# A change to a kernel

A Trainium2 kernel in Tile. Each change is traced through the code before it is run; then its result is given, and at the end why.

## The inputs

From the reference program:

~~~python
kernel_name = 'mk_gnn_resnorm_d1_gnn_r8_4b4870'
~~~

The reference program's inputs, by name, type and shape:

~~~text
x: float32 [6250, 128]
src: int32 [200000]
dst: int32 [200000]
edge_type_32: int32 [200000]
node_type_16: int32 [6250]
L0_gnn_Wk: float32 [2, 16, 128, 128]
L0_gnn_Wq: float32 [2, 16, 128, 128]
L0_gnn_Wv: float32 [2, 16, 128, 128]
L0_gnn_Wa: float32 [2, 16, 128, 128]
L0_gnn_Watt: float32 [2, 8, 32, 16, 16]
L0_gnn_Wmsg: float32 [2, 8, 32, 16, 16]
L0_gnn_pri: float32 [2, 8, 32]
L0_gnn_skip: float32 [2, 16]
L0_gnn_ln_g: float32 [2, 128]
L0_gnn_ln_b: float32 [2, 128]
L0_gnn_ff_w: float32 [128, 128]
L0_gnn_ff_b: float32 [128]
~~~

## The kernel

This version passes the check below. Parts that the changes do not touch are left out, as marked.

~~~python
import math
from contextlib import ExitStack
import concourse.bass as bass
import concourse.tile as tile
from concourse import mybir
from concourse.bass import ds
from concourse.masks import make_identity
from concourse._compat import with_exitstack
F32 = mybir.dt.float32
BF16 = mybir.dt.bfloat16
I32 = mybir.dt.int32
AF = mybir.ActivationFunctionType
ALU = mybir.AluOpType
AX = mybir.AxisListType
P = 128
CH = 16
ROUND = 16
RING = 64
BINS = 64
NBLK = 512
GT = 4
FAR = float(1 << 21)
NEG = -1e30
HUGE = 3e38
# ... lines 25 to 32 stand in the diff
    for s in range(int(4 * lam) + 64):
        below += p
        tail.append(n * (1.0 - below))
        p *= lam / (s + 1)
    out = []
    for t in range(tiles):
        allowed = max(0.02, t * P - 2.0 * math.sqrt(t * P))
        out.append(max(4, next(s for s, x in enumerate(tail) if x <= allowed)))
    return out
@with_exitstack
def gnn_kernel(ctx: ExitStack, tc: tile.TileContext, x, src, dst, etype, ntype, Wk, Wq, Wv, Wa,
               Watt, Wmsg, pri, skip, ln_g, ln_b, ff_w, ff_b, out):
    nc = tc.nc
    N, D = x.shape
    E = src.shape[0]
    L, NT = Wk.shape[:2]
    H, RT, HS = Watt.shape[1:4]
    NTILE = -(-N // P)
    NP = NTILE * P
    KB = NBLK // P
    BL = -(-E // NBLK)
    EC = KB * BL
    EP = P * EC
    ELAST = E - (P - 1) * EC
# ... lines 57 to 63 stand in the diff
    assert max(profile) + 1 <= RING
    NODST = BINS * P - 1
    dram = ctx.enter_context(tc.tile_pool(name="dram", bufs=1, space=bass.MemoryType.DRAM))
    const = ctx.enter_context(tc.tile_pool(name="const", bufs=1))
    def dtile(name, shape, dt=F32):
        return dram.tile(shape, dt, tag=name, name=name)
    tables = [dtile(f"table{i}", [ROWS, ROW]) for i in range(L)]
    qrows = dtile("qrows", [NP, P])
    hid = dtile("hid", [NP, P])
    xperm = dtile("xperm", [NP, P])
    tyrow = dtile("tyrow", [NP])
    states = [dtile(f"state{i}", [NP, 2 * H + P]) for i in range(L)]
    recs = dtile("recs", [NP, 4], I32)
    over = dtile("over", [NP, 2], I32)
# ... lines 78 to 81 left out
    ident = ctile("ident", [P, P])
    make_identity(nc, ident)
    eps = ctile("eps", [P, 1])
    nc.vector.memset(eps, EPS)
    init = ctile("init", [P, 2 * H + P])
    nc.vector.memset(init, 0.0)
    nc.vector.memset(init[:, 0:H], MINIT)
    for state in states:
        nc.sync.dma_start(
            out=state.rearrange("(t p) c -> p t c", p=P),
            in_=init[:, None, :].to_broadcast([P, NTILE, 2 * H + P]),
        )
    def rows_bc(name, ap):
        t = ctile(name, [P, ap.shape[-1]])
        nc.sync.dma_start(out=t, in_=ap[None, :].to_broadcast([P, ap.shape[-1]]))
        return t
    idx_all = ctile("idx_all", [P, SLOTS], I32)
    pen_all = ctile("pen_all", [P, SLOTS], BF16)
    rec = ctile("rec", [P, NTILE, 4], I32)
    alpha = [ctile(f"al{i}", [P, NTILE]) for i in range(L)]
    beta = [ctile(f"be{i}", [P, NTILE]) for i in range(L)]
    n_over = ctile("n_over", [1, 1], I32)
    keep = ExitStack()
    kp = keep.enter_context(tc.tile_pool(name="keep", bufs=1, side="right"))
    bounds = kp.tile([P, KB], F32, tag="bounds", name="bounds")
    prep = ExitStack()
    pp = prep.enter_context(tc.tile_pool(name="prep", bufs=1, side="right"))
# ... lines 109 to 118 left out
    before = pp.tile([P, 1], I32, tag="before")
    nc.vector.memset(before, -1)
    nc.sync.dma_start(out=before[1:P], in_=bass.AP(tensor=dst.tensor, offset=dst.offset + EC - 1,
                                                  ap=[[EC, P - 1], [1, 1]]))
    comb = pp.tile([P, EC], I32, tag="comb")
    nc.vector.scalar_tensor_tensor(comb, src_i, float(RT), typ_i, op0=ALU.mult, op1=ALU.add)
    dst_f = pp.tile([P, EC + 1], F32, tag="dst_f")
    nc.vector.tensor_copy(dst_f[:, 1:], dst_i)
    nc.vector.tensor_copy(dst_f[:, 0:1], before)
# ... lines 128 to 135 left out
    with tc.tile_pool(name="prep_ps", bufs=1, space=bass.MemoryType.PSUM) as pps:
# ... lines 137 to 139 left out
        nc.vector.tensor_reduce(bad, tmp, axis=AX.X, op=ALU.add)
# ... lines 141 to 146 left out
    with tc.If(unsorted > 0):
        sort_edges(tc, ident, dst_i, comb, dsort, csort, EC, NTILE, N, EP)
# ... lines 149 to 152 left out
    wp = ctx.enter_context(tc.tile_pool(name="wp", bufs=1))
    ap = ctx.enter_context(tc.tile_pool(name="ap", bufs=2))
    def bank(i):
        return ps.tile([P, GT * P], F32, tag=f"b{i}", name=f"b{i}")
    def load_typed(name, w, bufs=1):
        t = wp.tile([P, NT, P], F32, tag=name, name=name, bufs=bufs)
        nc.sync.dma_start(out=t, in_=w.rearrange("t d o -> d t o"))
        return t
    pp = keep.enter_context(tc.tile_pool(name="prep2", bufs=1, side="right"))
# ... lines 162 to 171 left out
    for t0 in range(0, NC1, CB):
# ... lines 173 to 182 left out
    blk = pp.tile([P, NC1], F32, tag="blk")
# ... lines 184 to 188 left out
    for t0 in range(0, NC1, CB):
        n = min(CB, NC1 - t0)
        part = sp.tile([P, CB, BL], I32, tag="part", name="part")
        for t in range(n):
            nc.gpsimd.indirect_dma_start(
                out=part[:, t], out_offset=None, in_=dsort,
                in_offset=bass.IndirectOffsetOnAxis(ap=blk_i[:, t0 + t : t0 + t + 1], axis=0),
                bounds_check=NBLK - 1, oob_is_err=False)
# ... lines 197 to 199 left out
    nc.vector.scalar_tensor_tensor(begin, blk, float(BL), begin, op0=ALU.mult, op1=ALU.add)
# ... lines 201 to 235 left out
    for c0 in range(0, BT, 448):
        for lhs, to in ((ones_b, total), (upper, ahead)):
# ... lines 238 to 253 left out
        tc.declare_no_dep(s.ins, group="recs", reason="every node has a position of its own")
# ... lines 255 to 257 left out
    pp = stage.enter_context(tc.tile_pool(name="slots", bufs=1, side="right"))
# ... lines 259 to 261 left out
    slot = pp.tile([P, RING], F32, tag="slot")
    nc.gpsimd.iota(slot, pattern=[[1, RING]], base=0, channel_multiplier=0, allow_small_or_imprecise_dtypes=True)
    empty = pp.tile([P, SLOTS], F32, tag="empty")
    for t in range(NTILE):
        span = slice(offset[t], offset[t] + profile[t])
        nc.gpsimd.indirect_dma_start(
            out=idx_all[:, span], out_offset=None, in_=csort,
            in_offset=bass.IndirectOffsetOnAxis(ap=rec[:, t, 0:1], axis=1),
            bounds_check=EP - 1, oob_is_err=False)
        nc.vector.tensor_scalar(empty[:, span], slot[:, : profile[t]], deg_p[:, t : t + 1], None, op0=ALU.is_ge)
    nc.vector.tensor_scalar(pen_all, empty, -HUGE, HUGE, op0=ALU.mult, op1=ALU.add)
    nc.vector.scalar_tensor_tensor(pen_all, empty, NEG, pen_all, op0=ALU.mult, op1=ALU.add)
# ... lines 274 to 290 left out
    for g in GROUPS:
        n = len(g)
        diag = pp.tile([P, GT, P], BF16, tag="diag", name="diag", bufs=2)
        nc.vector.tensor_tensor(diag[:, :n], ident[:, None, :].to_broadcast([P, n, P]),
                                ty[:, g[0] : g[0] + n, None].to_broadcast([P, n, P]), op=ALU.mult)
        row_ps = bank(2)
        nc.tensor.matmul(row_ps[0:1, : n * P], ones_b[:, 0:1], diag[:, :n].rearrange("p j m -> p (j m)"),
                         start=True, stop=True)
        row = pp.tile([1, GT * P], F32, tag="row", name="row", bufs=2)
        nc.scalar.copy(row[:, : n * P], row_ps[0:1, : n * P])
        nc.sync.dma_start(out=tyrow[g[0] * P : (g[0] + n) * P][None, :], in_=row[:, : n * P])
    kinds = pp.tile([P, NT], F32, tag="kinds")
    nc.gpsimd.iota(kinds, pattern=[[1, NT]], base=0, channel_multiplier=0, allow_small_or_imprecise_dtypes=True)
    one_of = pp.tile([P, NTILE, NT], F32, tag="one_of")
    nc.vector.tensor_tensor(one_of, ty[:, :, None].to_broadcast([P, NTILE, NT]),
                            kinds[:, None, :].to_broadcast([P, NTILE, NT]), op=ALU.is_equal)
    for i in range(L):
        sk = pp.tile([P, NT], F32, tag="sk", name=f"sk{i}")
        nc.sync.dma_start(out=sk, in_=skip[i][None, :].to_broadcast([P, NT]))
        pick = pp.tile([P, NTILE, NT], F32, tag="pick", name=f"pick{i}")
        nc.vector.tensor_tensor(pick, one_of, sk[:, None, :].to_broadcast([P, NTILE, NT]), op=ALU.mult)
        nc.vector.tensor_reduce(alpha[i], pick, axis=AX.X, op=ALU.add)
# ... lines 313 to 315 left out
        nc.vector.tensor_scalar(beta[i], alpha[i], -1.0, 1.0, op0=ALU.mult, op1=ALU.add)
        nc.vector.tensor_scalar(alpha[i], alpha[i], 0.5, None, op0=ALU.mult)
    for g in GROUPS:
        n = len(g)
        xg = pp.tile([P, GT, P], F32, tag="xg", name="xg", bufs=2)
        if g[-1] == NTILE - 1:
            nc.vector.memset(xg, 0.0)
        for j, t in enumerate(g):
            nc.gpsimd.indirect_dma_start(
                out=xg[:, j], out_offset=None, in_=x,
                in_offset=bass.IndirectOffsetOnAxis(ap=rec[:, t, 2:3], axis=0),
                bounds_check=N - 1, oob_is_err=False)
        nc.sync.dma_start(out=xperm[g[0] * P : (g[0] + n) * P].rearrange("(j p) d -> p j d", p=P), in_=xg[:, :n])
    g_bc = [rows_bc(f"g{i}", ln_g[i]) for i in range(L)]
    b_bc = [rows_bc(f"b{i}", ln_b[i]) for i in range(L)]
# ... lines 331 to 333 left out
    def load_nodes(pool, n0, n):
        t = pool.tile([P, GT, P], F32, tag="rows", name="rows")
        full = min(n, (N - n0) // P)
        if full < n:
            nc.vector.memset(t, 0.0)
        if full:
            nc.sync.dma_start(out=t[:, :full], in_=x[n0 : n0 + full * P].rearrange("(j p) d -> p j d", p=P))
        if full < n:
            left = N - n0 - full * P
            nc.sync.dma_start(out=t[:left, full], in_=x[n0 + full * P : N])
        return t
    def load_group(pool, tag, ap, t0, n):
        t = pool.tile([P, GT, P], F32, tag=tag, name=tag)
        nc.sync.dma_start(out=t[:, :n], in_=ap[t0 * P : (t0 + n) * P].rearrange("(j p) d -> p j d", p=P))
        return t
    def load_types(n0, n, by_position):
        tf = ap.tile([P, GT * P], F32, tag="types", name="types")
        if by_position:
            nc.sync.dma_start(out=tf[:, :n], in_=tyrow[ds(n0, n)][None, :].to_broadcast([P, n]))
            return tf
        ti = ap.tile([P, GT * P], I32, tag="types_i", name="types_i", bufs=1)
        valid = min(n, N - n0)
        if valid < n:
            nc.vector.memset(ti, -1)
        nc.sync.dma_start(out=ti[:, :valid], in_=ntype[n0 : n0 + valid][None, :].to_broadcast([P, valid]))
        nc.vector.tensor_copy(tf[:, :n], ti[:, :n])
        return tf
    def load_blocks(name, w):
        wide = 2 if ROWT else H
        t = wp.tile([P, RT, wide * HS], F32, tag=name, name=name)
        nc.vector.memset(t, 0.0)
        for h in range(H):
            c = h % wide * HS
            nc.sync.dma_start(out=t[h * HS : (h + 1) * HS, :, c : c + HS], in_=w[h].rearrange("t d o -> d t o"))
        return t
    def load_project(layer):
        w = {"k": load_typed("wk", Wk[layer]), "v": load_typed("wv", Wv[layer])}
        bk = load_blocks("bk", Watt[layer])
        bv = load_blocks("bv", Wmsg[layer])
        pr = wp.tile([P, RT], F32, tag="pr", name="pr")
        for h in range(H):
            nc.sync.dma_start(out=pr[h * HS : (h + 1) * HS], in_=pri[layer, h][None, :].to_broadcast([HS, RT]))
# ... lines 376 to 408 stand in the diff
        for t0 in range(0, RT, per):
            for half, (c, blk) in enumerate((("k", bk), ("v", bv))):
                for g in range(P // width):
                    rows = slice(g * width, (g + 1) * width)
                    evacuations[0] += 1
                    tab = bank(banks[evacuations[0] % len(banks)])
                    nc.tensor.matmul(tab, cT[c][rows, nodes], blk[rows, t0 : t0 + per].rearrange("p t o -> p (t o)"),
                                     start=True, stop=True)
                    c0 = half * P + g * width
                    to = st[:, t0 : t0 + per, c0 : c0 + width]
                    if both and evacuations[0] % 16 in (1, 3, 6, 8, 10, 13, 15):
                        nc.vector.tensor_copy(to, tab.rearrange("p (t o) -> p t o", o=width))
                    else:
# ... lines 422 to 428 stand in the diff
    w, bk, bv = load_project(0)
    for t0 in range(0, NTILE, GT):
# ... lines 431 to 442 stand in the diff
    keep.close()
    rp = ctx.enter_context(tc.tile_pool(name="ring", bufs=1, side="right"))
    ring = rp.tile([P, RING, ROW], F32, tag="ring", name="ring")
    nc.vector.memset(ring, 0.0)
    low = rp.tile([P, NTILE, 2], I32, tag="low", name="low")
    bp = ctx.enter_context(tc.tile_pool(name="bp", bufs=2))
    def gather(layer, idx, s, place):
        nc.gpsimd.indirect_dma_start(
            out=ring[:, place], out_offset=None, in_=tables[layer],
            in_offset=bass.IndirectOffsetOnAxis(ap=idx[:, s : s + 1], axis=0),
# ... lines 453 to 526 stand in the diff
        with tc.For_i(0, rounds, 1):
            nc.sync.dma_start(out=over.rearrange("(t p) c -> p t c", p=P), in_=low)
            with tc.For_i(0, NP, P) as n0:
                lo = bp.tile([P, 2], I32, tag="lo", name="lo")
                nc.sync.dma_start(out=lo, in_=over[ds(n0, P)])
                wi = bp.tile([P, ROUND], I32, tag="wi", name="wi")
                nc.vector.memset(wi, 0)
                nc.gpsimd.indirect_dma_start(
                    out=wi, out_offset=None, in_=csort,
                    in_offset=bass.IndirectOffsetOnAxis(ap=lo[:, 0:1], axis=1), bounds_check=EP - 1, oob_is_err=False)
                lo_f = bp.tile([P, 1], F32, tag="lo_f", name="lo_f")
                nc.vector.tensor_copy(lo_f, lo[:, 1:2])
                no = bp.tile([P, ROUND], F32, tag="no", name="no")
                nc.gpsimd.iota(no, pattern=[[1, ROUND]], base=0, channel_multiplier=0,
                               allow_small_or_imprecise_dtypes=True)
                nc.vector.tensor_scalar(no, no, lo_f, None, op0=ALU.is_ge)
                limit = bp.tile([P, ROUND], F32, tag="limit", name="limit")
                nc.vector.tensor_scalar(limit, no, -HUGE, HUGE, op0=ALU.mult, op1=ALU.add)
                nc.vector.scalar_tensor_tensor(no, no, NEG, limit, op0=ALU.mult, op1=ALU.add)
# ... lines 546 to 552 stand in the diff
                for i in range(ROUND):
# ... lines 554 to 661 stand in the diff
        while a < b:
            m = min(b - a, CH, RING - a % RING)
# ... lines 664 to 712 stand in the diff
            tc.tile_pool(name="cnt_ps", bufs=1, space=bass.MemoryType.PSUM) as cps:
        def tl(name, cols, dt=F32):
            return cp.tile([P, cols], dt, tag=name, name=name)
        lanes = tl("lanes", P)
        nc.gpsimd.iota(lanes, pattern=[[1, P]], base=0, channel_multiplier=0,
                       allow_small_or_imprecise_dtypes=True)
        part = tl("part", 1)
        nc.gpsimd.iota(part, pattern=[[1, 1]], base=0, channel_multiplier=1,
                       allow_small_or_imprecise_dtypes=True)
        lower = tl("lower", P)
        nc.vector.tensor_scalar(lower, lanes, part, None, op0=ALU.is_lt)
# ... lines 724 to 727 left out
        rank = tl("rank", EC)
        seen = tl("seen", NTILE)
        nc.vector.memset(seen, 0.0)
        def split(c):
# ... lines 732 to 744 left out
            nc.vector.tensor_scalar(oh_lo, lanes, lo, None, op0=ALU.is_equal)
            oh_hi = tl("oh_hi", NTILE)
            nc.vector.tensor_scalar(oh_hi, lanes[:, :NTILE], hi, None, op0=ALU.is_equal)
            return d_f, oh_lo, oh_hi
        def look_up(oh_lo, oh_hi, values, to):
            t_ps = cps.tile([P, P], F32, tag="t_ps", name="t_ps")
            nc.tensor.transpose(t_ps, oh_lo, ident)
            oh_t = tl("oh_t", P)
            nc.vector.tensor_copy(oh_t, t_ps)
# ... lines 754 to 756 left out
            nc.vector.tensor_tensor(picked, s_ps, oh_hi, op=ALU.mult)
            nc.vector.tensor_reduce(to, picked, axis=AX.X, op=ALU.add)
        with tc.For_i(0, EC, 1) as c:
            d_f, oh_lo, oh_hi = split(c)
            d_ps = cps.tile([P, P], F32, tag="d_ps", name="d_ps")
            nc.tensor.transpose(d_ps, d_f.to_broadcast([P, P]), ident)
            same = tl("same", P)
            nc.vector.scalar_tensor_tensor(same, d_ps, d_f, lower, op0=ALU.is_equal, op1=ALU.mult)
            r0 = tl("r0", 1)
            nc.vector.tensor_reduce(r0, same, axis=AX.X, op=ALU.add)
# ... lines 767 to 769 left out
            nc.vector.tensor_copy(rank[:, ds(c, 1)], r1)
# ... lines 771 to 773 left out
        sums = tl("sums", NTILE)
        sum_ps = cps.tile([P, NTILE], F32, tag="s_ps", name="sum_ps")
        nc.tensor.matmul(sum_ps, ones, seen, start=True, stop=True)
        nc.vector.tensor_copy(sums, sum_ps)
# ... lines 778 to 780 left out
        nc.vector.tensor_tensor_scan(starts, none, sums, 0.0, op0=ALU.add, op1=ALU.add)
        nc.vector.tensor_sub(starts, starts, sums)
# ... lines 783 to 785 left out
        with tc.For_i(0, EC, 1) as c:
            d_f, oh_lo, oh_hi = split(c)
            to = tl("to", 1)
            look_up(oh_lo, oh_hi, starts, to)
            r1 = tl("r1", 1)
            nc.vector.tensor_copy(r1, rank[:, ds(c, 1)])
            nc.vector.tensor_tensor(to, to, r1, op=ALU.add)
            nc.vector.tensor_scalar(r1, d_f, float(N), FAR, op0=ALU.is_ge, op1=ALU.mult)
            to_i = tl("to_i", 1, I32)
            nc.vector.tensor_tensor(to_i, to, r1, op=ALU.add)
            for rows, t in ((dsort, dst_i), (csort, comb)):
# ... lines 797 to 804 left out
def kernel(**inputs):
# ... lines 806 to 812 left out
    for name in _INS:
        a = _np.ascontiguousarray(inputs[name])
        arrays[f"in_{name}_dram"] = a
        args.append(nc.dram_tensor(f"in_{name}_dram", a.shape, _mybir.dt.from_np(a.dtype), kind="ExternalInput").ap())
    args.append(nc.dram_tensor("out_0_dram", inputs["x"].shape, F32, kind="ExternalOutput").ap())
# ... lines 818 to 821 left out
~~~

## The check

Each version is built for the chip and then run in the instruction-level simulator with its race detector on. The run must end, and the outputs must be finite and agree with the reference within bounds. A version can fail by a data race, a semaphore race, a deadlock, NaN or inf, wrong values, a read of memory that it has not written, or a refusal by the build. The simulator fills memory that was never written with NaN and refuses most reads of bytes that still belong to an earlier tile. Tile gives a tile its slot at its first write; tiles of one tag take their slots in the order in which the code first writes them, while other ready work may be reordered; a deadlock over slots is found when the kernel is built.

## Change 1, to the kernel above

~~~diff
--- before.py
+++ after.py
@@ -25,8 +25,73 @@
 MINIT = -1e25
 EPS = 1e-5
 ROWT = True
-STEPS = {("queries", 0): 9, ("queries", 1): 1, ("behind", False): 20, ("tile", False): 8,
-         ("behind", True): 12, ("tile", True): 0}
+XM = 4
+PLAN_US = None
+GATHER_US = 1.31
+HOP_US = 0.12
+class When:
+    def __init__(self):
+        self.us = None
+class Lock:
+    def __init__(self):
+        self.free, self.queue = 0.0, []
+    def take(self):
+        w = When()
+        if self.free is None:
+            self.queue.append(w)
+        else:
+            w.us, self.free = self.free, None
+        return w
+    def give(self, us):
+        if self.queue:
+            self.queue.pop(0).us = us
+        else:
+            self.free = us
+class Plan:
+    def __init__(self, us=0.0):
+        self.free = {e: us for e in ("PE", "DVE", "ACT", "POOL", "SP")}
+        self.threads, self.born = [], 0
+    def spawn(self, steps, rank, us=0.0):
+        self.born += 1
+        t = [rank, self.born, us, steps, None]
+        self.threads.append(t)
+        self.step(t, None)
+    def step(self, t, us):
+        try:
+            t[4] = t[3].send(us)
+        except StopIteration:
+            self.threads.remove(t)
+    def start(self, t):
+        engines, _, needs = t[4]
+        us = t[2]
+        for x in needs:
+            at = x.us if isinstance(x, When) else x
+            if at is None:
+                return None
+            us = max(us, at)
+        names = engines if isinstance(engines, tuple) else (engines,)
+        took = t[4][1] if isinstance(t[4][1], tuple) else (t[4][1],) * len(names)
+        return min((max(us, self.free[e]) + d, max(us, self.free[e]), e) for e, d in zip(names, took))
+    def run(self):
+        while self.threads:
+            best = None
+            for t in self.threads:
+                at = self.start(t)
+                if at is not None:
+                    key = (at[1], t[0], t[1])
+                    if best is None or key < best[0]:
+                        best = (key, t, at)
+            assert best is not None, "the plan is stuck"
+            _, t, (end, _, e) = best
+            self.free[e] = end
+            end += HOP_US
+            self.step(t, (end, e) if isinstance(t[4][0], tuple) else end)
+def dve_us(n):
+    return 0.08 + n / 960
+def act_us(n):
+    return 0.12 + n / 1250
+def pe_us(n):
+    return 0.06 + n / 600
 def slot_profile(n, e, tiles):
     lam = e / n
     p, below, tail = math.exp(-lam), 0.0, []
@@ -57,7 +122,8 @@
     assert D == P and H * HS == P and 0 < ELAST <= EC and NTILE < BINS and GT * P == 512
     ROWS = NP * RT
     ROW = 2 * P
-    GROUPS = [list(range(t, min(t + GT, NTILE))) for t in range(0, NTILE, GT)]
+    cut = [*range(0, NTILE - 5, GT), *range(NTILE - 5, NTILE, 2), NTILE]
+    GROUPS = [list(range(a, b)) for a, b in zip(cut, cut[1:])]
     profile = slot_profile(N, E, NTILE)
     offset = [sum(profile[:t]) for t in range(NTILE)]
     SLOTS = sum(profile)
@@ -376,33 +442,95 @@
         nc.vector.tensor_scalar(pr, pr, float(HS) ** -0.5, None, op0=ALU.mult)
         nc.vector.tensor_tensor(bk, bk, pr[:, :, None].to_broadcast(list(bk.shape)), op=ALU.mult)
         return w, bk, bv
-    def transposed(rows, n):
+    def transposed(rows, n, needs=()):
+        us = yield "PE", 4 * pe_us(P), needs
+        t_ps = bank(4)
+        for j in range(n):
+            nc.tensor.transpose(t_ps[:, j * P : (j + 1) * P], rows[:, j], ident)
+        return t_ps, us
+    def typed(xT, types, M, maps, to, needs):
+        acc, busy, masks = {}, {}, {}
+        def mask(t):
+            us = yield "DVE", dve_us(M), [*needs, busy.get(t - XM, 0.0)]
+            xm = ap.tile([P, GT * P], F32, tag="xm", name="xm", bufs=XM)
+            nc.vector.scalar_tensor_tensor(xm[:, :M], types[:, :M], float(t), xT[:, :M],
+                                           op0=ALU.is_equal, op1=ALU.mult)
+            masks[t] = xm, us
+        yield from mask(0)
+        yield from mask(1)
+        for t in range(NT):
+            xm, us = masks.pop(t)
+            for c, w in maps.items():
+                end = yield "PE", pe_us(M), [us, *needs]
+                if t == 0:
+                    acc[c] = bank(to[c])
+                nc.tensor.matmul(acc[c][:, :M], w[:, t], xm[:, :M], start=(t == 0), stop=(t == NT - 1))
+            busy[t] = end
+            if t + 2 < NT:
+                yield from mask(t + 2)
+        return acc, end
+    def run(steps):
+        try:
+            at = steps.send(None)
+            while True:
+                at = steps.send((0.0, at[0][0]) if isinstance(at[0], tuple) else 0.0)
+        except StopIteration as end:
+            return end.value
+    st = wp.tile([P, RT, ROW], F32, tag="st", name="st")
+    def table_rows(cT, j, bk, bv, banks, needs):
+        nodes = slice(j * P, (j + 1) * P)
+        width = 2 * HS if ROWT else P
+        per = GT * P // width
+        i, last = 0, 0.0
+        for t0 in range(0, RT, per):
+            for half, (c, blk) in enumerate((("k", bk), ("v", bv))):
+                for g in range(P // width):
+                    rows = slice(g * width, (g + 1) * width)
+                    us = yield "PE", 0.32, needs
+                    tab = bank(banks[i % len(banks)])
+                    i += 1
+                    nc.tensor.matmul(tab, cT[c][rows, nodes], blk[rows, t0 : t0 + per].rearrange("p t o -> p (t o)"),
+                                     start=True, stop=True)
+                    c0 = half * P + g * width
+                    to = st[:, t0 : t0 + per, c0 : c0 + width]
+                    us, e = yield ("ACT", "DVE"), (act_us(512), dve_us(512) + 0.3), [us, *needs]
+                    if e == "ACT":
+                        nc.scalar.copy(to, tab.rearrange("p (t o) -> p t o", o=width))
+                    else:
+                        nc.vector.tensor_copy(to, tab.rearrange("p (t o) -> p t o", o=width))
+                    last = max(last, us)
+        return last
+    def columns(acc, c, M, needs=(), tag=None):
+        us = yield "ACT", act_us(M), needs
+        t = ap.tile([P, GT * P], F32, tag=tag or c + "T", name=tag or c + "T", bufs=1)
+        nc.scalar.copy(t[:, :M], acc[c][:, :M])
+        return t, us
+    def transposed0(rows, n):
         t_ps = bank(4)
         for j in range(n):
             nc.tensor.transpose(t_ps[:, j * P : (j + 1) * P], rows[:, j], ident)
         return t_ps
-    def typed(xT, types, M, maps):
+    def typed0(xT, types, M, maps):
         acc = {c: bank("kvq".index(c)) for c in maps}
         for t0 in range(0, NT, 2):
-            xm = ap.tile([P, 2, GT * P], F32, tag="xm", name="xm")
+            xm = [ap.tile([P, GT * P], F32, tag="xm", name="xm", bufs=XM) for i in range(2)]
             for i in range(2):
-                nc.vector.scalar_tensor_tensor(xm[:, i, :M], types[:, :M], float(t0 + i), xT[:, :M],
+                nc.vector.scalar_tensor_tensor(xm[i][:, :M], types[:, :M], float(t0 + i), xT[:, :M],
                                                op0=ALU.is_equal, op1=ALU.mult)
             for i in range(2):
                 for c, w in maps.items():
-                    nc.tensor.matmul(acc[c][:, :M], w[:, t0 + i], xm[:, i, :M],
+                    nc.tensor.matmul(acc[c][:, :M], w[:, t0 + i], xm[i][:, :M],
                                      start=(t0 + i == 0), stop=(t0 + i == NT - 1))
             yield
         return acc
-    def run(steps):
+    def run0(steps):
         while True:
             try:
                 next(steps)
             except StopIteration as end:
                 return end.value
     evacuations = [0]
-    st = wp.tile([P, RT, ROW], F32, tag="st", name="st")
-    def table_rows(cT, j, bk, bv, banks, both):
+    def table_rows0(cT, j, bk, bv, banks, both):
         nodes = slice(j * P, (j + 1) * P)
         width = 2 * HS if ROWT else P
         per = GT * P // width
@@ -422,7 +550,7 @@
                         nc.scalar.copy(to, tab.rearrange("p (t o) -> p t o", o=width))
                     if g % 2:
                         yield
-    def columns(acc, c, M):
+    def columns0(acc, c, M):
         t = ap.tile([P, GT * P], F32, tag=c + "T", name=c + "T", bufs=1)
         nc.scalar.copy(t[:, :M], acc[c][:, :M])
         return t
@@ -431,12 +559,12 @@
         n0, n = t0 * P, min(GT, NTILE - t0)
         rows = load_nodes(ap, n0, n)
         types = load_types(n0, n * P, False)
-        acc = run(typed(transposed(rows, n), types, n * P, w))
-        cT = {c: columns(acc, c, n * P) for c in "kv"}
+        acc = run0(typed0(transposed0(rows, n), types, n * P, w))
+        cT = {c: columns0(acc, c, n * P) for c in "kv"}
         for j in range(n):
             r0 = (n0 + j * P) * RT
             dest = tables[0][r0 : r0 + P * RT].rearrange("(p t) c -> p t c", t=RT)
-            run(table_rows(cT, j, bk, bv, (3, 7, 6, 5, 2), True))
+            run0(table_rows0(cT, j, bk, bv, (3, 7, 6, 5, 2), True))
             for s0 in range(0, RT, 8):
                 nc.sync.dma_start(out=dest[:, s0 : s0 + 8], in_=st[:, s0 : s0 + 8])
     stage.close()
@@ -453,74 +581,78 @@
             bounds_check=ROWS - 1, oob_is_err=False)
     def heads(t):
         return t.rearrange("p (h d) -> p h d", h=H)
-    def attend(layer, pieces, pen, n, q, before, acc, free):
+    def attend(layer, pieces, pen, n, q, before, acc, landed, free, needs):
+        got = yield "SP", 0.4, ()
         state = bp.tile([P, 2 * H + P], F32, tag="state", name="state")
         nc.sync.dma_start(out=state, in_=before)
-        sc = bank(6)[:, : (n + 1) * H].rearrange("p (s h) -> p s h", h=H)
-        s0 = 0
+        got += 2.5
+        s0, sc = 0, None
         for r in pieces:
             m = r.stop - r.start
             kk = ring[:, r, :P]
+            us = yield "DVE", dve_us(m * P), [*landed[s0 : s0 + m], *needs]
+            if sc is None:
+                sc = bank(6)[:, : (n + 1) * H].rearrange("p (s h) -> p s h", h=H)
             nc.vector.tensor_tensor(kk, kk, q[:, None, :].to_broadcast([P, m, P]), op=ALU.mult)
-            yield
+            us = yield "DVE", dve_us(m * P), ()
             nc.vector.tensor_reduce(sc[:, s0 : s0 + m], kk.rearrange("p s (h d) -> p s h d", h=H), axis=AX.X, op=ALU.add)
             s0 += m
-            yield
+        yield "DVE", 4 * dve_us(n * H) + 0.2, [got]
         nc.vector.tensor_tensor(sc[:, :n], sc[:, :n], pen[:, :n, None].to_broadcast([P, n, H]), op=ALU.min)
         nc.vector.tensor_copy(sc[:, n], state[:, :H])
         top = bp.tile([P, H], F32, tag="top", name="top")
         nc.vector.tensor_reduce(top, sc.rearrange("p s h -> p h s"), axis=AX.X, op=ALU.max)
+        us = yield "DVE", 0.0, ()
         nc.vector.tensor_tensor(sc, sc, top[:, None, :].to_broadcast([P, n + 1, H]), op=ALU.subtract)
+        exped = yield "ACT", act_us(n * H) + 1.0, [us]
         nc.scalar.activation(sc, sc, AF.Exp)
-        yield
+        s0 = held = 0
+        sums, left, fresh = None, [], True
         den = bp.tile([P, H], F32, tag="den", name="den")
+        for r in pieces:
+            m = r.stop - r.start
+            vv = ring[:, r, P:]
+            us = yield "DVE", dve_us(m * P), [exped]
+            nc.vector.tensor_tensor(
+                vv.rearrange("p s (h d) -> p s h d", h=H), vv.rearrange("p s (h d) -> p s h d", h=H),
+                sc[:, s0 : s0 + m, :, None].to_broadcast([P, m, H, HS]), op=ALU.mult)
+            left += [slice(c, min(c + GT, r.stop)) for c in range(r.start, r.stop, GT)]
+            if m >= GT or not fresh:
+                left.sort(key=lambda c: c.start - c.stop)
+                summed = yield "PE", sum(pe_us((c.stop - c.start) * P) for c in left), [us]
+                if sums is None:
+                    sums = bank(7)
+                for c in left:
+                    nc.tensor.matmul(sums[:, : (c.stop - c.start) * P], ident, ring[:, c, P:],
+                                     start=fresh, stop=(c is left[-1] and s0 + m == n))
+                    fresh = False
+                left = []
+            s0 += m
+            held += m
+            if not left:
+                free(held, summed)
+                held = 0
+        yield "DVE", dve_us(n * H) + 0.5, [exped]
         nc.vector.tensor_reduce(den, sc[:, :n].rearrange("p s h -> p h s"), axis=AX.X, op=ALU.add)
         nc.vector.tensor_tensor(state[:, H : 2 * H], state[:, H : 2 * H], sc[:, n], op=ALU.mult)
         nc.vector.tensor_tensor(den, den, state[:, H : 2 * H], op=ALU.add)
         nc.vector.tensor_tensor(heads(acc), heads(state[:, 2 * H :]),
                                 sc[:, n, :, None].to_broadcast([P, H, HS]), op=ALU.mult)
-        on_pe = layer == L - 1
+        us = yield "DVE", dve_us(GT * P) + 0.25, [summed]
         add = bp.tile([P, P], F32, tag="add", name="add")
-        sums, left, fresh = bank(7) if on_pe else None, [], True
-        s0 = held = 0
-        for r in pieces:
-            m = r.stop - r.start
-            vv = ring[:, r, P:]
-            nc.vector.tensor_tensor(
-                vv.rearrange("p s (h d) -> p s h d", h=H), vv.rearrange("p s (h d) -> p s h d", h=H),
-                sc[:, s0 : s0 + m, :, None].to_broadcast([P, m, H, HS]), op=ALU.mult)
-            yield
-            if on_pe:
-                left += [slice(c, min(c + GT, r.stop)) for c in range(r.start, r.stop, GT)]
-                if m >= GT or not fresh:
-                    left.sort(key=lambda c: c.start - c.stop)
-                    for c in left:
-                        nc.tensor.matmul(sums[:, : (c.stop - c.start) * P], ident, ring[:, c, P:],
-                                         start=fresh, stop=(c is left[-1] and s0 + m == n))
-                        fresh = False
-                    left = []
-            else:
-                nc.vector.tensor_reduce(add, vv.rearrange("p s c -> p c s"), axis=AX.X, op=ALU.add)
-                nc.vector.tensor_tensor(acc, acc, add, op=ALU.add)
-            s0 += m
-            held += m
-            if not left:
-                free(held)
-                held = 0
-            yield
-        if on_pe:
-            nc.vector.tensor_reduce(add, sums.rearrange("p (j c) -> p c j", j=GT), axis=AX.X, op=ALU.add)
-            nc.vector.tensor_tensor(acc, acc, add, op=ALU.add)
+        nc.vector.tensor_reduce(add, sums.rearrange("p (j c) -> p c j", j=GT), axis=AX.X, op=ALU.add)
+        nc.vector.tensor_tensor(acc, acc, add, op=ALU.add)
         return top, den
-    def query(xT, types, M, wq, n, to):
-        acc = yield from typed(xT, types, M, {"q": wq})
-        qT = columns(acc, "q", M)
-        return q_rows(qT, n, to)
-    def q_rows(qT, n, to):
+    def query(xT, types, M, wq, n, to, needs):
+        acc, us = yield from typed(xT, types, M, {"q": wq}, {"q": to}, needs)
+        qT, us = yield from columns(acc, "q", M, [us])
+        return (yield from q_rows(qT, n, to, [us]))
+    def q_rows(qT, n, to, needs=()):
+        us = yield "PE", 4 * pe_us(P), needs
         q_ps = bank(to)
         for j in range(n):
             nc.tensor.transpose(q_ps[:, j * P : (j + 1) * P], qT[:, j * P : (j + 1) * P], ident)
-        return q_ps.rearrange("p (j m) -> p j m", j=GT)
+        return q_ps.rearrange("p (j m) -> p j m", j=GT), us
     def attend_over(layer, wq):
         rounds = nc.values_load(n_over[0:1, 0:1], min_val=0, max_val=E // ROUND + 1)
         nc.vector.tensor_copy(low, ov)
@@ -546,7 +678,8 @@
                 if layer == 0:
                     xs = ap.tile([P, GT, P], F32, tag="rows", name="xs")
                     nc.sync.dma_start(out=xs[:, 0], in_=xperm[ds(n0, P)])
-                    q = run(query(transposed(xs, 1), load_types(n0, P, True), P, wq, 1, 5))[:, 0]
+                    xT = run(transposed(xs, 1))[0]
+                    q = run(query(xT, load_types(n0, P, True), P, wq, 1, 5, ()))[0][:, 0]
                 else:
                     q = bp.tile([P, P], F32, tag="qs", name="qs", bufs=1)
                     nc.sync.dma_start(out=q, in_=qrows[ds(n0, P)])
@@ -554,108 +687,150 @@
                     gather(layer, wi, i, i)
                 after = bp.tile([P, 2 * H + P], F32, tag="after", name="after", bufs=1)
                 top, den = run(attend(layer, [slice(0, ROUND)], no, ROUND, q, states[layer][ds(n0, P)],
-                                      after[:, 2 * H :], lambda m: None))
+                                      after[:, 2 * H :], [0.0] * ROUND, lambda m, us: None, ()))
                 nc.vector.tensor_copy(after[:, :H], top)
                 nc.vector.tensor_copy(after[:, H : 2 * H], den)
                 nc.sync.dma_start(out=states[layer][ds(n0, P)], in_=after)
             nc.vector.tensor_scalar(low[:, :, 0], low[:, :, 0], float(ROUND), None, op0=ALU.add)
             nc.vector.tensor_scalar(low[:, :, 1], low[:, :, 1], float(-ROUND), None, op0=ALU.add)
     fp = ctx.enter_context(tc.tile_pool(name="fp", bufs=1))
+    on_pool = [None]
     def norm(h, n):
+        us = yield "DVE", n * 0.55, ()
         mv = fp.tile([P, GT, 2], F32, tag="mv", name="mv")
         for j in range(n):
             bst = fp.tile([P, 6], F32, tag="bst", name="bst", bufs=2)
             nc.vector.bn_stats(bst, h[:, j])
             nc.vector.bn_aggr(mv[:, j], bst)
+        us = yield "ACT", 1.6, [us]
         rs = fp.tile([P, GT], F32, tag="rs", name="rs")
         nc.scalar.activation(rs[:, :n], mv[:, :n, 1], AF.Sqrt, bias=eps)
+        us = yield "DVE", 0.2 + n * dve_us(P), [us]
         nc.vector.reciprocal(rs[:, :n], rs[:, :n])
         for j in range(n):
             nc.vector.tensor_scalar(h[:, j], h[:, j], mv[:, j, 0:1], rs[:, j : j + 1], op0=ALU.subtract, op1=ALU.mult)
-    def finish(layer, wa, hag, t0, n):
+        return us
+    def finish(layer, wa, hag, t0, n, turn, used, needs):
         M = n * P
+        got = yield "SP", 0.9, [turn]
         xs = load_group(fp, "xs", hid if layer else xperm, t0, n)
         types = load_types(t0 * P, M, True)
-        acc = yield from typed(transposed(hag, n), types, M, {"v": wa})
-        yT = columns(acc, "v", M)
+        turn_a = locks["a"].take()
+        xT, us = yield from transposed(hag, n, [*needs, locks["t"].take()])
+        used.us = us
+        acc, us = yield from typed(xT, types, M, {"v": wa}, {"v": 0}, [us, got + 3.0, turn_a])
+        yT, us = yield from columns(acc, "v", M, [us], "yT")
+        locks["a"].give(us)
+        us = yield "PE", n * pe_us(P), [us]
         y = bank(4)
         for j in range(n):
             nc.tensor.transpose(y[:, j * P : (j + 1) * P], yT[:, j * P : (j + 1) * P], ident)
         y3 = y.rearrange("p (j m) -> p j m", j=GT)[:, :n]
-        yield
+        us = yield "ACT", act_us(M) + 1.0, [us]
         h = fp.tile([P, GT, P], F32, tag="h", name="h")
         nc.scalar.activation(h[:, :n], y3, AF.Tanh, scale=0.5)
+        us = yield "DVE", dve_us(M), [us]
         nc.vector.scalar_tensor_tensor(h[:, :n], h[:, :n], 1.0, y3, op0=ALU.add, op1=ALU.mult)
-        yield
+        locks["t"].give(us)
         for j in range(n):
             t = t0 + j
+            xs_us = yield "ACT", 0.3, [got + 3.0]
             nc.scalar.activation(xs[:, j], xs[:, j], AF.Copy, scale=beta[layer][:, t : t + 1])
+            us = yield "DVE", dve_us(P), [us, xs_us]
             nc.vector.scalar_tensor_tensor(h[:, j], h[:, j], alpha[layer][:, t : t + 1], xs[:, j], op0=ALU.mult, op1=ALU.add)
-        norm(h, n)
-        yield
+        yield from norm(h, n)
+        yield "DVE", dve_us(M), ()
         nc.vector.tensor_tensor(h[:, :n], h[:, :n], g_bc[layer][:, None, :].to_broadcast([P, n, P]), op=ALU.mult)
+        us = yield "DVE", dve_us(M), ()
         nc.vector.tensor_tensor(h[:, :n], h[:, :n], b_bc[layer][:, None, :].to_broadcast([P, n, P]), op=ALU.add)
-        return h, types
-    def project_next(h, types, t0, n, weights, wq):
+        return h, types, us
+    def scatter(out_, idx, rows, bound, group):
+        s = nc.gpsimd.indirect_dma_start(
+            out=out_, out_offset=bass.IndirectOffsetOnAxis(ap=idx, axis=0), in_=rows, in_offset=None,
+            bounds_check=bound, oob_is_err=False)
+        keep_ = [on_pool[0]] if on_pool[0] is not None else []
+        tc.declare_no_dep(s.ins, group=group, keep=keep_, reason="every node has rows of its own")
+        tc.add_to_no_dep_group(group, s.ins)
+        on_pool[0] = s.ins
+    def project_next(h, types, t0, n, weights, wq, done, needs):
         w, bk, bv = weights
         M = n * P
+        yield "SP", 0.4, needs
         nc.sync.dma_start(out=hid[t0 * P : t0 * P + M].rearrange("(j p) d -> p j d", p=P), in_=h[:, :n])
-        acc = yield from typed(transposed(h, n), types, M, {**w, "q": wq})
-        cT = {c: columns(acc, c, M) for c in "kvq"}
+        turn = [locks["t"].take(), locks["a"].take(), locks["b"].take()]
+        xT, us = yield from transposed(h, n, [*needs, *turn])
+        acc, us = yield from typed(xT, types, M, {**w, "q": wq}, {"k": 0, "v": 1, "q": 2}, [us, *turn])
+        cT, end = {}, us
+        for c in "kvq":
+            cT[c], us = yield from columns(acc, c, M, [end])
+        locks["a"].give(us)
+        locks["h"].give(us)
+        done.us = us
+        qr, us = yield from q_rows(cT["q"], n, 4, [us])
+        us = yield "ACT", act_us(M), [us]
         q = ap.tile([P, GT, P], F32, tag="q", name="q")
-        nc.scalar.copy(q[:, :n], q_rows(cT["q"], n, 4)[:, :n])
+        nc.scalar.copy(q[:, :n], qr[:, :n])
+        locks["t"].give(us)
+        yield "SP", 0.4, [us]
         nc.sync.dma_start(out=qrows[t0 * P : t0 * P + M].rearrange("(j p) d -> p j d", p=P), in_=q[:, :n])
         by_node = tables[1].rearrange("(n t) c -> n (t c)", t=RT)
-        for j in range(n):
-            yield from table_rows(cT, j, bk, bv, (3, 0, 1, 2), False)
-            s = nc.gpsimd.indirect_dma_start(
-                out=by_node, out_offset=bass.IndirectOffsetOnAxis(ap=rec[:, t0 + j, 2:3], axis=0),
-                in_=st.rearrange("p t c -> p (t c)"), in_offset=None, bounds_check=NP - 1, oob_is_err=False)
-            tc.declare_no_dep(s.ins, group="by_node", reason="every node has table rows of its own")
-            tc.add_to_no_dep_group("by_node", s.ins)
-    def head(h, t0, n):
-        oT = columns({"k": transposed(h, n)}, "k", n * P)
+        sent = 0.0
+        for j in range(n):
+            filled = yield from table_rows(cT, j, bk, bv, (1, 2), [sent])
+            us = yield "POOL", GATHER_US, [filled + 0.5]
+            scatter(by_node, rec[:, t0 + j, 2:3], st.rearrange("p t c -> p (t c)"), NP - 1, "by_node")
+            sent = us + 15.0
+        locks["b"].give(us)
+    def head(h, t0, n, needs):
+        got = yield "SP", 0.4, ()
+        turn = locks["t"].take()
+        xT, us = yield from transposed(h, n, [*needs, turn])
+        oT, us = yield from columns({"k": xT}, "k", n * P, [us])
+        us = yield "PE", n * pe_us(P), [us]
         z = bank(4)
         for j in range(n):
             nc.tensor.matmul(z[:, j * P : (j + 1) * P], oT[:, j * P : (j + 1) * P], fw, start=True, stop=True)
         res = load_group(fp, "xs", xperm, t0, n)
+        us = yield "DVE", dve_us(n * P), [us]
         o = fp.tile([P, GT, P], F32, tag="o", name="o")
         nc.vector.tensor_tensor(o[:, :n], z.rearrange("p (j m) -> p j m", j=GT)[:, :n],
                                 fb_bc[:, None, :].to_broadcast([P, n, P]), op=ALU.add)
+        locks["t"].give(us)
+        yield "DVE", dve_us(n * P), [got + 3.0]
         nc.vector.tensor_tensor(o[:, :n], o[:, :n], res[:, :n], op=ALU.add)
-        norm(o, n)
-        for j in range(n):
-            s = nc.gpsimd.indirect_dma_start(
-                out=out, out_offset=bass.IndirectOffsetOnAxis(ap=rec[:, t0 + j, 2:3], axis=0),
-                in_=o[:, j], in_offset=None, bounds_check=N - 1, oob_is_err=False)
-            tc.declare_no_dep(s.ins, group="out", reason="every node has a row of its own")
-            tc.add_to_no_dep_group("out", s.ins)
-    def behind(layer, g, hag, wa, weights):
+        us = yield from norm(o, n)
+        for j in range(n):
+            us = yield "POOL", GATHER_US, [us + 1.3]
+            scatter(out, rec[:, t0 + j, 2:3], o[:, j], N - 1, "out")
+        locks["h"].give(us + 2.0)
+    def behind(layer, g, hag, wa, weights, used, needs):
         t0, n = g[0], len(g)
-        h, types = yield from finish(layer, wa, hag, t0, n)
+        done = When()
+        h, types, us = yield from finish(layer, wa, hag, t0, n, locks["h"].take(), used, needs)
         if layer == L - 1:
-            head(h, t0, n)
+            yield from head(h, t0, n, [us])
         else:
-            yield from project_next(h, types, t0, n, weights, load_typed("wq", Wq[layer + 1]))
-    def queries(layer, i, to):
+            yield from project_next(h, types, t0, n, weights, load_typed("wq", Wq[layer + 1]), done, [us])
+    def queries(layer, i, to, ready):
         t0, n = GROUPS[i][0], len(GROUPS[i])
+        got = yield "SP", 0.9, ()
         if layer:
-            rows, q_ps = load_group(ap, "q", qrows, t0, n), bank((5, 3)[i % 2])
+            rows = load_group(ap, "q", qrows, t0, n)
+            us = yield "PE", n * pe_us(P), [got + 3.0]
+            q_ps = bank((5, 3)[i % 2])
             for j in range(n):
                 nc.tensor.matmul(q_ps[:, j * P : (j + 1) * P], ident, rows[:, j], start=True, stop=True)
             to.append(q_ps.rearrange("p (j m) -> p j m", j=GT))
+            ready.us = us
             return
         xs = load_group(ap, "rows", xperm, t0, n)
         types = load_types(t0 * P, n * P, True)
-        to.append((yield from query(transposed(xs, n), types, n * P, load_typed("wq", Wq[0]), n, (5, 7)[i % 2])))
-    def advance(later):
-        if not later:
-            return
-        try:
-            next(later[0][0])
-            later[0][1] = max(1, later[0][1] - 1)
-        except StopIteration:
-            later.pop(0)
+        turn = locks["t"].take()
+        xT, us = yield from transposed(xs, n, [got + 3.0, turn])
+        q, us = yield from query(xT, types, n * P, load_typed("wq", Wq[0]), n, (5, 3)[i % 2], [us])
+        locks["t"].give(us)
+        to.append(q)
+        ready.us = us
     pieces = []
     for t in range(NTILE):
         a, b, mine_ = offset[t], offset[t] + profile[t], []
@@ -664,49 +839,50 @@
             mine_.append(slice(a % RING, a % RING + m))
             a += m
         pieces.append(mine_)
-    for layer in range(L):
-        last = layer == L - 1
-        attend_over(layer, load_typed("wq", Wq[layer]) if layer == 0 else None)
-        asked, freed = [0], [0]
-        def free(m):
-            freed[0] += m
-            while asked[0] < min(SLOTS, freed[0] + RING):
-                gather(layer, idx_all, asked[0], asked[0] % RING)
-                asked[0] += 1
-        free(0)
-        wa = load_typed("wa", Wa[layer])
-        weights = None if last else load_project(layer + 1)
-        qs = []
-        run(queries(layer, 0, qs))
-        later = []
+    def gathers(layer, landed, freed):
+        for s in range(SLOTS):
+            us = yield "POOL", GATHER_US, [freed[s - RING]] if s >= RING else []
+            gather(layer, idx_all, s, s % RING)
+            on_pool[0] = None
+            landed[s].us = us + 2.5
+    def attends(layer, plan, wa, weights, landed, freed):
+        qs, ready = [], [When() for _ in GROUPS]
+        used = [When() for _ in GROUPS]
+        freed_to = [0]
+        def free(m, us):
+            for s in range(freed_to[0], freed_to[0] + m):
+                freed[s].us = us
+            freed_to[0] += m
+        plan.spawn(queries(layer, 0, qs, ready[0]), 1)
         for i, g in enumerate(GROUPS):
+            yield "SP", 0.0, [ready[i]] + ([used[i - 2]] if i > 1 else [])
             if i + 1 < len(GROUPS):
-                later.insert(0, [queries(layer, i + 1, qs), STEPS["queries", layer]])
+                plan.spawn(queries(layer, i + 1, qs, ready[i + 1]), 1, plan.free["DVE"])
             hag = fp.tile([P, GT, P], F32, tag="hag", name="hag", bufs=2)
-            pauses = sum(4 * len(pieces[t]) + 1 for t in g)
             for j, t in enumerate(g):
                 span = slice(offset[t], offset[t] + profile[t])
-                steps = attend(layer, pieces[t], pen_all[:, span], profile[t], qs[i][:, j],
-                               states[layer][t * P : (t + 1) * P], hag[:, j], free)
-                while True:
-                    try:
-                        next(steps)
-                    except StopIteration as end:
-                        _, den = end.value
-                        break
-                    todo = sum(k for _, k in later)
-                    for _ in range(-(-todo // max(pauses, 1))):
-                        advance(later)
-                    pauses -= 1
+                _, den = yield from attend(layer, pieces[t], pen_all[:, span], profile[t], qs[i][:, j],
+                                           states[layer][t * P : (t + 1) * P], hag[:, j], landed[span], free, [ready[i]])
+                us = yield "DVE", 0.3 + dve_us(P), ()
                 nc.vector.tensor_scalar(den, den, 1e-30, None, op0=ALU.max)
                 nc.vector.reciprocal(den, den)
                 nc.vector.tensor_tensor(heads(hag[:, j]), heads(hag[:, j]),
                                         den[:, :, None].to_broadcast([P, H, HS]), op=ALU.mult)
-            while later:
-                advance(later)
-            later.append([behind(layer, g, hag, wa, weights), STEPS["behind", last] + len(g) * STEPS["tile", last]])
-        while later:
-            advance(later)
+            plan.spawn(behind(layer, g, hag, wa, weights, used[i], [us]), 2, us)
+    for layer in range(L):
+        last = layer == L - 1
+        locks = {c: Lock() for c in "tabh"}
+        attend_over(layer, load_typed("wq", Wq[layer]) if layer == 0 else None)
+        wa = load_typed("wa", Wa[layer])
+        weights = None if last else load_project(layer + 1)
+        landed, freed = [When() for _ in range(SLOTS)], [When() for _ in range(SLOTS)]
+        plan = Plan()
+        with tc.manual_schedule():
+            plan.spawn(gathers(layer, landed, freed), 0)
+            plan.spawn(attends(layer, plan, wa, weights, landed, freed), 0)
+            plan.run()
+        if PLAN_US is not None:
+            PLAN_US.append(dict(plan.free))
 def sort_edges(tc, ident, dst_i, comb, dsort, csort, EC, NTILE, N, EP):
     nc = tc.nc
     with tc.tile_pool(name="cnt", bufs=1, side="right") as cp, \
~~~

### Trace

1. Hunks in order.
 - Lines 25: `STEPS` goes; `XM`, `When`, `Lock` and `Plan` arrive. This is Python run at build, and it fixes the emission order.
 - Line 57: `GROUPS` ends in groups of 2, 2 and 1.
 - Line 376: `transposed`, `typed`, `table_rows` and `columns` become timed generators. Old forms stay with suffix 0. `xm` is four tiles of 2 KiB instead of two of 4 KiB. A tag `yT` is added (2 KiB).
 - Line 453: `attend` sums on PE through bank 7 in both layers. `query` returns a pair.
 - Line 546: `attend_over` uses the new `run`.
 - Line 554: `finish`, `project_next`, `head`, `behind`, `queries` use locks t, a, b, h. Query banks are 5 and 3. `scatter` has a `keep`.
 - Line 664: `gathers` and `attends` are threads inside `tc.manual_schedule()`.

2. Groups. With NTILE = 49 the cut is 0, 4, ..., 40, 44, 46, 48, 49: eleven groups of 4, then 2, 2, 1, every tile once. No size exceeds GT, so banks and `[P, GT, P]` tiles hold them.

3. Planner mechanics. `run` picks a thread, adds the time, and `step` resumes the generator, which emits up to its next yield. `spawn` inside a step happens after the loop over `threads`, so no iteration is disturbed. The tuple case sends `(end, e)`, which `us, e = yield ("ACT", "DVE")` unpacks. The second `run` handles strings the same way, so `run(transposed(xs, 1))[0]` and `run(query(...))[0][:, 0]` get the tile.

4. Ring. Could a gather be emitted before the reads of its old slot? `[freed[s - RING]]` is set by `free(held, summed)`, called after the matmuls reading `ring[:, c, P:]`. Reads need `landed[s0 : s0 + m]`, set after `gather`. For s = 64 the need is `freed[0]`. The order holds, and Tile adds the waits.

5. Bank 7 in `attend`. The reduce reads all 512 columns. `left.sort` puts a four-wide chunk first with `start=True`, writing all 512. In the rounds the piece is 16 wide. The columns are written and the bits cleared, as the Trainium skill's PSUM page asks of a group's first matmul.

6. Other banks. In the plan, bank 4 is taken only under lock t. Bank 0 is under a. Banks 1 and 2 are used by `typed` with t, a, b held and by `table_rows` with b held. Bank 6 belongs to the sequential `attends`. Bank 5 or 3 for query i+1 was last read in group i-1, emitted before that query is spawned. No bank tile meets a later first write while it still has reads to come.

7. SBUF tags. `hag` has two buffers, and `used[i - 2]` guards the third. `xs`, `h`, `mv`, `o` are under h. `kT` and `vT` are under b, `qT` under t, `yT` under a. `types` has two buffers and at most one query and one finish live. In the plan, `xm` is used only inside `typed`, always under t.

8. Tag `wq` remains. `def load_typed(name, w, bufs=1)` gives one slot. `queries` calls `load_typed("wq", Wq[0])` after `transposed`, with t held. `behind` evaluates `load_typed("wq", Wq[layer + 1])` as an argument of `project_next`. That comes after `finish` has given t back at `locks["t"].give(us)`, and before `project_next` takes t again. Is the load under any lock that a query also holds? Lock h is held, but queries never take h. So nothing orders the two loads.

9. Can they overlap? The removed STEPS give sizes: queries took 9 steps, meaning NT/2 yields plus an end, so NT = 16. `("behind", False): 20` = 8 + 3 + 8 + 1 agrees. The tile count 8 gives RT = 32.
 A four-tile query therefore runs `typed` for 16 × `pe_us(512)` = 16 × 0.91, about 15 µs. The tail of `finish` after its t release is four short ops, `norm` (2.2 + 1.6 + 0.7) and two DVE ops of 0.6: about 7 µs uncontended.
 A query that waits on t while `finish` holds it is therefore still in its masks and matmuls when `behind` emits its `wq` load.

10. Does a query queue during a finish? Usually query i+1 and behind i-1 are spawned together. The query starts at `plan.free["DVE"]`, 0.12 µs earlier, and takes t first; then there is no conflict.
 But `attends` starts group i only at `[ready[i]] + ([used[i - 2]] ...)`, and `used` is set right after the transposes of `finish`, which then holds t for another 15 µs or more. Whenever the layer is paced by `behind`, group i starts there and spawns query i+1 inside the window.

11. Is layer 0 so paced? One project holds b for 48 matmuls (about 44 µs). Then come four tiles of 16 evacuations plus `sent = us + 15.0`, about 25 µs each: some 150 µs per group of four. Gathers for a group of four need 1.31 µs per slot, so below roughly 28 slots per tile `behind` is slower. Profiles shrink along the tiles, and the tail groups have 2, 2 and 1 tiles. The profiles are not computed here, so this is likely rather than shown. The one-tile query alone would be close: 16 × 0.27 µs against 7 µs.

12. What the overlap does. Query matmuls 0 to k are emitted, then the new `wq` tile's first write on SP, then query matmuls k+1 to 15 reading the old tile. The only slot is released after those later reads, while the order under `manual_schedule` is the emitted one. On the chip's queues SP stalls at that DMA. The query's next mask can sit behind DVE ops waiting for a `state` DMA issued later on SP, which closes the cycle.
 The mirror case is worse: with project's `wq` loaded and a query ahead in t's queue, the query's load needs project's matmuls, which come after the query's on PE. The old loop ran `later[0]` to its end before the next, so this could not arise there.

13. Remaining places. `st` is rewritten after its scatter is emitted, since within a group both are in one thread and lock b keeps two projects apart. Lock cycles: `finish` holds a and waits for t, while the t holder (a query, or an earlier project past its columns) never waits for a. So the planner itself is not stuck. The printed lines do not show how `keep=` and `manual_schedule` act. SBUF growth is 2 KiB, and the total cannot be formed.

14. Weighing. Rings, banks and other tags are guarded. The single-slot `wq`, loaded outside lock t by one thread and inside it by another, is not, and the planned durations make an overlap likely in layer 0. The forecast is a deadlock over that slot found when the kernel is built. A pass remains possible if the plan never starts a query inside a finish; the riskiest access would then still be the `wq` load, closed only by query i+1 taking t before finish i-1.

Verdict before the run: it deadlocks (chance of passing: 42 in 100).

### Result

The version passed the check.

## Why change 1 passed

A near version deadlocked:

~~~text
DeadlockException: Deadlock detected!
Tile wa_18566 (needed by I-18567, InstDMACopy from kernel.py::225) is waiting for a slot of tag 'wa' (without tag= or offset=, a tile's tag is its name) of pool 'wp' (bufs=1); all of that tag's slots are held by wa_5470.
Tile vT_7707 (needed by I-7708, InstTensorCopy from kernel.py::506) is waiting for a slot of tag 'vT' (without tag= or offset=, a tile's tag is its name) of pool 'ap' (bufs=1); all of that tag's slots are held by vT_7099.
If the tiles on a line above must be live at the same time, raise bufs= for their tag or give some of them another tag.
  line 994, in kernel: with _tile.TileContext(nc) as tc:
~~~

From that version to this one:

~~~diff
--- before.py
+++ after.py
@@ -501,7 +501,7 @@
                     last = max(last, us)
         return last
-    def columns(acc, c, M, needs=()):
+    def columns(acc, c, M, needs=(), tag=None):
         us = yield "ACT", act_us(M), needs
-        t = ap.tile([P, GT * P], F32, tag=c + "T", name=c + "T", bufs=1)
+        t = ap.tile([P, GT * P], F32, tag=tag or c + "T", name=tag or c + "T", bufs=1)
         nc.scalar.copy(t[:, :M], acc[c][:, :M])
         return t, us
@@ -720,5 +720,5 @@
         used.us = us
         acc, us = yield from typed(xT, types, M, {"v": wa}, {"v": 0}, [us, got + 3.0, turn_a])
-        yT, us = yield from columns(acc, "v", M, [us])
+        yT, us = yield from columns(acc, "v", M, [us], "yT")
         locks["a"].give(us)
         us = yield "PE", n * pe_us(P), [us]
@@ -800,8 +800,8 @@
         nc.vector.tensor_tensor(o[:, :n], o[:, :n], res[:, :n], op=ALU.add)
         us = yield from norm(o, n)
-        locks["h"].give(us)
         for j in range(n):
             us = yield "POOL", GATHER_US, [us + 1.3]
             scatter(out, rec[:, t0 + j, 2:3], o[:, j], N - 1, "out")
+        locks["h"].give(us + 2.0)
     def behind(layer, g, hag, wa, weights, used, needs):
         t0, n = g[0], len(g)
~~~

The easiest place to break is `project_next`. It copies `kT` and `vT`, gives back a and h, then reads both in `table_rows` for every tile while it holds only b. The next group's `finish` needs h, a and t, but not b. Its copy of the typed result can therefore be emitted between those reads. `yT, us = yield from columns(acc, "v", M, [us], "yT")` gives that copy a slot of its own.

The near version called `columns(acc, "v", M, [us])`, so the copy took the single slot `vT`. Its message fits: `vT_7707`, needed by a copy (I-7708), waits for the slot of `vT_7099`. The message does not name the writers, but inside a layer's plan only `finish` and `project_next` write `vT`. Lock b keeps two projects apart and h two finishes, and a project starts only after its own finish has read its copy, so the holder is a project and the waiter the next finish. The slot is released only after table matmuls emitted later. Their results are evacuated on ACT or DVE, and ACT is the queue where the blocked copy stands. The stuck `wa` load of the next layer likely follows from the same stall.

The rule comes from the code and the message: under `manual_schedule`, a tile's first write on a `bufs=1` tag must not be emitted ahead of the holder's remaining reads where those reads wait for work behind that write on its engine. The build found the cycle, so no program reached a chip. The other hunk moves the return of lock h in `head` behind the scatters that read `o`; `head` writes no `vT`, so that hunk does not bear on this message.

The trace in hindsight. Steps 8 to 12 followed `wq`. The overlap of loads is possible from the code, but step 11 rested on profiles it did not compute, and step 12 on a mask that "can sit behind" a later `state` load. Neither was replayed through `Plan`. The pass shows that no cycle formed; whether the loads ever overlapped is not run.

Step 7 held the answer in one line, "`kT` and `vT` are under b", and did not ask why `yT` exists. It is also wrong on "`yT` under a": `locks["a"].give(us)` precedes the transposes that read `yT`. Locks t and h, still held there, protect it. Nor is every `kT` under b: `head` writes and reads its `kT` under t and h.

Step 9's RT = 32 does follow, since the old `table_rows` yields RT/4 times per tile whichever head size lets it yield. In step 9, `norm` ends with 0.2 + 4 × 0.21, about 1.05 µs, not 0.7, and the "four short ops" are four on ACT and four on DVE.

The passing version still has the `wq` pattern of steps 8 to 12; this plan does not deadlock on it.

To carry over. When lock-guarded threads set the emission order, check for each `bufs=1` tag that every writer's first write is kept behind the previous tile's last emitted read, by some lock held across both, by one sequential thread or by when the thread is spawned, and that a lock relied on is not given back before that read.
